# A change to a kernel

A Trainium2 kernel in raw Bass. Each change is traced through the code before it is run; then its result is given, and at the end why.

## The inputs

From the reference program:

~~~python
kernel_name = 'mk_decoder_preln_d1_seqx_r8_5eba38'
~~~

The reference program's inputs, by name, type and shape:

~~~text
x: float32 [2, 256, 512]
ctx_4096: float32 [2, 512, 512]
L0_attn_norm_w: float32 [512]
L0_attn_in_proj_w: float32 [18560, 512]
L0_attn_conv_w: float32 [10240, 4]
L0_attn_conv_b: float32 [10240]
L0_attn_dt_bias: float32 [128]
L0_attn_A_log: float32 [128]
L0_attn_Dp: float32 [128]
L0_attn_gnorm_w: float32 [8192]
L0_attn_out_proj_w: float32 [512, 8192]
L0_xattn_x1_scale: float32 [1]
L0_xattn_x1_zp: float32 [1]
L0_xattn_x2_scale: float32 [1]
L0_xattn_x2_zp: float32 [1]
L0_ffn_W: float32 [512, 512]
L0_ffn_b: float32 [512]
L0_ffn_A: float32 [512, 32]
L0_ffn_Bmat: float32 [32, 512]
L0_ffn_LiMEs: float32 [8, 32]
~~~

## The kernel

This version passes the check below. Parts that the changes do not touch are left out, as marked.

~~~python
import concourse.bass as bass
from concourse import mybir
from contextlib import ExitStack
D = 512
B, S = 2, 256
T = B * S
P = 128
TT = T // P
KT = D // P
HEADS, HD, GROUPS = 128, 64, 8
INNER = HEADS * HD
PAIRS = INNER // P
PPG = PAIRS // GROUPS
TAPS = 4
W_IN = 2 * KT * P
W_ALL = W_IN + D
N_PAR = 8
W_ROW = W_ALL + N_PAR
BC_W = 2 * KT * P
BC_ROW = BC_W + 2 * (TAPS + 1)
CTX = 512
EXPERTS, RANK = 8, 32
GATE = RANK + EXPERTS
MJ = S + P
EPS, EPS_RMS, EPS_G = 1e-5, 1e-5, 1e-5
CENTRE = 128.0
ROUND = 1.5 * 2.0 ** 23
OUT_SCALE = 16.0 / RANK
WARM_UP = 40
NEVER = -3.0e38
def late(count):
    return not isinstance(count, int) or count > 0
def build(nc, x_d, ctx_d, wdt_d, dtpar_d, normw_d, wmain_d, wbc_d, quant_d, wffn_d, ffnb_d,
          gate_d, bmat_d, limes_d, limest_d, out_d):
    f32, f32r, bf16 = mybir.dt.float32, mybir.dt.float32r, mybir.dt.bfloat16
    ALU, ACT, AX = mybir.AluOpType, mybir.ActivationFunctionType, mybir.AxisListType
    ds = bass.ds
    with ExitStack() as ctx:
        def sb(name, shape, dt=f32):
            return ctx.enter_context(nc.sbuf_tensor(name, shape, dt))
        def sem(name):
            return ctx.enter_context(nc.semaphore(name))
        cs_dram = nc.dram_tensor("cs_rows", [HEADS, T], f32).ap()
# ... lines 44 to 122 left out
        def ctxq(n):
            return ctx_raw[:, n - 1, :].bitcast(bf16)[:, 0:D] if n else ctx_first[:]
        def wffn(k, lower):
            if k < 2:
                return (wbc_lo if lower else wbc_hi)[:, k * D:(k + 1) * D]
            return (wffn_lo if lower else wffn_hi)[:, (k - 2) * D:(k - 1) * D]
        ps_out = ctx.enter_context(nc.psum_tensor("ps_out", [P, TT, D], f32))
        ps_h = ctx.enter_context(nc.psum_tensor("ps_h", [P, T], f32))
        ps_z = ctx.enter_context(nc.psum_tensor("ps_z", [P, T], f32))
        ps_y = ctx.enter_context(nc.psum_tensor("ps_y", [P, T], f32))
        ps_t = ctx.enter_context(nc.psum_tensor("ps_t", [P, T], f32))
# ... lines 134 to 146 left out
        dve_conv, dve_convbc, dve_hiddt = sem("dve_conv"), sem("dve_convbc"), sem("dve_hiddt")
# ... lines 148 to 152 left out
        pool_sq, pool_rstd = sem("pool_sq"), sem("pool_rstd")
# ... lines 154 to 163 left out
        def slots(eng, slot):
            for k in range(PPG):
                slot(eng, k, 0, k, True, False)
            with eng.Fori(1, GROUPS - 1) as g:
                for k in range(PPG):
                    slot(eng, PPG * g + k, g, k, False, False)
            for k in range(PPG):
                slot(eng, PPG * (GROUPS - 1) + k, GROUPS - 1, k, False, True)
        block = ctx.enter_context(nc.Block())
        @block.sync
        def _(eng):
# ... lines 175 to 191 left out
            def slot(eng, s, g, k, first, last):
                r = k % 4
                if not (first and k < 2):
                    if late(s - 3):
                        eng.wait_ge(dve_ylo, s - 3)
# ... lines 197 to 222 left out
        def _(eng):
# ... lines 224 to 240 left out
            def split_in(r4, r2):
                eng.tensor_scalar(win_hi[:, r2, :], w_raw[:, r4, 0:W_IN], 1.0, 0.0, ALU.mult,
                                  ALU.add).then_inc(pool_win, 1)
            def split_out(r4):
                eng.tensor_scalar(wout_hi[:, r4, :], w_raw[:, r4, W_IN:W_ALL], 1.0, 0.0,
                                  ALU.mult, ALU.add).then_inc(pool_wout, 1)
            def lower_in(r4, r2, n):
                eng.wait_ge(pool_win, n)
                eng.tensor_tensor(win_lo[:, r2, :], w_raw[:, r4, 0:W_IN], win_hi[:, r2, :].bitcast(f32),
                                  ALU.subtract).then_inc(low_win, 1)
            def lower_out(r4, n):
                eng.wait_ge(pool_wout, n)
                eng.tensor_tensor(wout_lo[:, r4, :], w_raw[:, r4, W_IN:W_ALL], wout_hi[:, r4, :].bitcast(f32),
                                  ALU.subtract).then_inc(low_wout, 1)
            def lower_bc(n):
                eng.wait_ge(pool_wbc, n)
                eng.tensor_tensor(wbc_lo[:], bc_raw[:, 0:BC_W], wbc_hi[:].bitcast(f32),
                                  ALU.subtract).then_inc(low_wbc, 1)
# ... lines 259 to 270 left out
            def own_sums(s, r2):
                eng.tensor_copy(cs_own[:, r2], cs_tok[:, :, ds(2 * s, 2)]).then_inc(pool_own, 1)
            never = eng.to_reg(NEVER)
            def select(r2):
                blocks = csx[:, r2].rearrange("p b h m -> p (b h) m")
                for to, at in ((0, 0), (S, P)):
                    eng.affine_select(out=blocks[:, :, to:to + P], in_=blocks[:, :, at:at + P],
                                      compare_op=ALU.is_ge, fill=never, base=0, pattern=[[0, 2 * B], [1, P]],
                                      channel_multiplier=-1).then_inc(pool_sel, 1)
# ... lines 280 to 283 left out
            def slot(eng, s, g, k, first, last):
                r2, r4 = k % 2, k % 4
                n4 = (k + 1) % 4
                if not (last and k == PPG - 1):
                    eng.wait_ge(w_in[n4], 16 * (2 * g + (k + 1) // 4 + 1))
                    if first and 0 < k < 3:
# ... lines 290 to 292 left out
                if k == 4:
                    eng.wait_ge(bc_in, 16 * (g + 2))
                    eng.wait_ge(pe_bc, 2 * g + 2)
                if not (last and k == PPG - 1):
                    if late(s):
                        eng.wait_ge(act_exp, s)
                    own_sums(s + 1, 1 - r2)
                if not (last and k == PPG - 1):
                    split_in(n4, (k + 1) % 2)
                    split_out(n4)
# ... lines 303 to 309 left out
                sum_squares(s, g, k, first)
                if k == 1 and not first:
                    eng.wait_ge(dve_ms, g)
                    eng.tensor_tensor(rstd[:], ms[:], half_neg[:], ALU.pow).then_inc(pool_rstd, 1)
            def sum_squares(s, g, k, first):
                if k == 1 or (first and k == 0):
                    return
                eng.wait_ge(act_sq, s)
                if k == 2:
                    if late(g):
                        eng.wait_ge(pe_ss, g)
                    eng.tensor_tensor(sqacc[:], sq[:, 0, :], sq[:, 1, :], ALU.add).then_inc(pool_sq, 1)
                else:
                    eng.wait_ge(pool_sq, (PPG - 1) * g + k - 2 if k else (PPG - 1) * (g - 1) + PPG - 2)
                    eng.tensor_tensor(sqacc[:], sqacc[:], sq[:, (k - 1) % 2, :], ALU.add).then_inc(pool_sq, 1)
# ... lines 325 to 329 left out
            def root(r, t):
                eng.wait_ge(ln_var, TT * r + t + 1)
                eng.tensor_tensor(lnr[:, r, t:t + 1], lnv[:, r, t:t + 1], half_neg[:, 0:1],
                                  ALU.pow).then_inc(ln_root, 1)
            def shift(t):
                eng.wait_ge(c_sum, 2)
                eng.wait_ge(r_add, t + 1)
                eng.tensor_tensor(qscaled[:, t, :], qscaled[:, t, :], ctxsum[:, t // 2, :], ALU.add).then_inc(x_shift, 1)
            def add_bias(t):
                eng.wait_ge(ffn_in, 64)
                eng.wait_ge(ln_out, TT + t + 1)
                eng.tensor_tensor(acc[:, t, :], acc[:, t, :], biasb[:], ALU.add).then_inc(bias_add, 1)
# ... lines 342 to 361 left out
        def _(eng):
# ... lines 363 to 371 left out
            def tap_bc(which, g, bank, out):
                base = BC_W + which * (TAPS + 1)
                eng.wait_ge(pe_bc, 2 * g + which + 1)
                if late(2 * g):
                    eng.wait_ge(act_bc, 2 * g + which)
                eng.activation(out, bank[:], ACT.Identity, bias=bc_raw[:, base + TAPS:base + TAPS + 1],
                               scale=bc_raw[:, base + TAPS - 1:base + TAPS]).then_inc(act_tapbc, 1)
            def silu_bc(which, g, src):
                eng.wait_ge(dve_convbc, 6 * g + 3 * which + 3)
                if late(2 * g):
                    eng.wait_ge(pe_cb, 2 * g)
                eng.activation(bcT[:, which, :], src, ACT.Silu).then_inc(act_bc, 1)
            def tap(s, g, k):
                r4 = k % 4
                eng.wait_ge(pe_hid, s + 1)
                eng.wait_ge(w_in[r4], 16 * (2 * g + k // 4 + 1))
                if late(s):
                    eng.wait_ge(act_hid, s)
                eng.activation(conv[:], ps_h[:], ACT.Identity, bias=w_raw[:, r4, W_ALL + 4:W_ALL + 5],
                               scale=w_raw[:, r4, W_ALL + 3:W_ALL + 4]).then_inc(act_tap, 1)
# ... lines 392 to 397 left out
            def slot(eng, s, g, k, first, last):
# ... lines 399 to 410 left out
                if k == 0:
                    tap_bc(1, g, ps_z, conv_bc[:])
                    silu_bc(1, g, conv_bc[:])
                if k == PPG - 1 and not last:
                    tap_bc(0, g + 1, ps_z, conv_bc[:])
                    silu_bc(0, g + 1, conv_bc[:])
# ... lines 417 to 419 left out
                finish_y(s, g, k, first)
                if not (last and k == PPG - 1):
                    decays(s + 1, k + 1)
                if first:
# ... lines 424 to 426 left out
            def decays(s, k):
                r2 = k % 2
                eng.wait_ge(pool_own, s + 1)
                eng.wait_ge(pool_sel, 2 * s + 2)
                if late(s - 1):
                    eng.wait_ge(pe_y, s - 1)
                for b in range(B):
                    for h in range(2):
                        for t, lo, n in ((2 * b, 0, S), (2 * b + 1, S, P)):
                            done = eng.activation(decay[:, r2, b, h, lo:lo + n], csx[:, r2, b, h, lo:lo + n],
                                                  ACT.Exp, bias=cs_own[:, r2, t, h:h + 1])
                done.then_inc(act_exp, 1)
            def hidden(s, k):
                eng.wait_ge(dve_conv, 3 * s + 3)
                if late(s - 1):
                    eng.wait_ge(dve_v, s - 1)
                eng.activation(hidT[:, k % 2, :], conv[:], ACT.Silu).then_inc(act_hid, 1)
            def gates(s, k):
                eng.wait_ge(pe_gate, s + 1)
                if late(s - 1):
                    eng.wait_ge(dve_yg, s - 1)
                eng.activation(gate[:, k % 2, :], ps_z[:], ACT.Silu).then_inc(act_gate, 1)
            def scale_context(k):
                if k == 0:
                    eng.wait_ge(ctx_in, 16)
                    eng.wait_ge(dve_half, 6)
                eng.activation(ctx_raw[:, k, :], ctx_raw[:, k, :], ACT.Identity, bias=qpar[:, 3:4],
                               scale=qinv[:, 1:2]).then_inc(act_ctx, 1)
            def finish_y(s, g, k, first):
                q2, q4 = (k - 1) % 2, (k - 1) % 4
                eng.wait_ge(dve_yg, s)
                if late(s - 2):
                    eng.wait_ge(pe_out, s - 2)
                eng.activation(y_hi[:, q2, :], yg[:, q2, :], ACT.Copy,
                               scale=w_raw[:, q4, W_ALL + 6:W_ALL + 7]).then_inc(act_yhi, 1)
                if not (first and k < 3):
                    gs, ks = (g, k - 3) if k >= 3 else (g - 1, k - 3 + PPG)
                    eng.wait_ge(pool_sq, (PPG - 1) * gs + max(ks, 1))
                eng.activation(sq[:, q2, :], yg[:, q2, :], ACT.Square).then_inc(act_sq, 1)
# ... lines 466 to 469 left out
            def column_sums(b):
                eng.wait_ge(c_mm, b + 1)
                eng.wait_ge(act_exp, PAIRS)
                eng.activation(ctxsum[:, b, :], work[2 + b][:], ACT.Identity, bias=qcon[:, 3:4],
                               scale=qcon[:, 0:1]).then_inc(c_sum, 1)
            def shifted(t):
                eng.wait_ge(x_mm, t + 1)
                eng.activation(rowsum[:, t:t + 1], ps_out[:, t, D // 2:D // 2 + 1], ACT.Copy,
                               scale=qcon[:, 1:2]).then_inc(r_sum, 1)
                eng.wait_ge(r_sum, t + 1)
                eng.wait_ge(q_round, t + 1)
                eng.activation(qscaled[:, t, :], work[t][:], ACT.Identity, bias=rowsum[:, t:t + 1]).then_inc(r_add, 1)
            def scaled(t):
                eng.wait_ge(ln_out, t + 1)
                eng.wait_ge(act_exp, PAIRS)
                eng.activation(qscaled[:, t, :], normed[:, t, :], ACT.Identity, bias=qpar[:, 1:2],
                               scale=qinv[:, 0:1]).then_inc(q_scaled, 1)
            def q_turned(t):
                eng.wait_ge(q_tr, t + 1)
                eng.wait_ge(dve_v, PAIRS)
                eng.activation(qT[:, t, :], ps_out[:, t, :].bitcast(bf16)[:, 0:D], ACT.Copy).then_inc(q_copy, 1)
            def n_upper(t):
                eng.wait_ge(n_tr, t + 1)
                eng.activation(xT_hi[:, t, :], ps_out[:, t, :], ACT.Copy).then_inc(n_hi, 1)
# ... lines 494 to 514 left out
            def gate_copy(t):
                eng.wait_ge(g_mm, t + 1)
                eng.activation(zh[:, t * P:(t + 1) * P], ps_out[0:GATE, t, 0:P], ACT.Copy).then_inc(g_copy, 1)
# ... lines 518 to 533 left out
        def _(eng):
            n_pre = [0]
            def pre(ins):
                n_pre[0] += 1
                ins.then_inc(pre_dve, 1)
# ... lines 539 to 577 left out
            def convolve(out, src, w, done, count):
                src_b = src.rearrange("p (b t) -> p b t", b=B)
                out_b = out.rearrange("p (b t) -> p b t", b=B)
                for n, back in enumerate((1, 2, 3)):
                    if n:
                        eng.wait_ge(done, count + n)
                    eng.scalar_tensor_tensor(out=out_b[:, :, back:], in0=src_b[:, :, 0:S - back],
                                             scalar=w[:, TAPS - 1 - back:TAPS - back], in1=out_b[:, :, back:],
                                             op0=ALU.mult, op1=ALU.add).then_inc(done, 1)
            def conv_group(which, g, bank, out):
                base = BC_W + which * (TAPS + 1)
                eng.wait_ge(act_tapbc, 2 * g + which + 1)
                convolve(out, bank[:], bc_raw[:, base:base + TAPS], dve_convbc, 6 * g + 3 * which)
# ... lines 591 to 604 left out
            def slot(eng, s, g, k, first, last):
                r2 = k % 2
                if not (first and k == 0):
                    scale_hidden(s, k)
                if k == 2 and not first:
                    add_group(g - 1)
                if k == PPG - 1 and not last:
                    conv_group(0, g + 1, ps_z, conv_bc[:])
                if k == 0:
# ... lines 614 to 616 left out
                if k == 0:
# ... lines 618 to 622 left out
                    eng.tensor_tensor(cbm[:, 0, :], ps_t[:, 0:MJ], causal[:], ALU.mult).then_inc(dve_cb, 1)
                if not (first and k == 0):
                    conv_hidden(s, k)
                if k == 1 and not first:
                    mean_squares(g - 1)
                if first and k == 1:
                    eng.wait_ge(pre_pool, 11 + TT)
                if not (first and k == 0):
                    combine(s, k)
                eng.wait_ge(act_exp, s + 1)
                if k == 0:
                    eng.wait_ge(dve_cb, 2 * g + 2)
                eng.tensor_tensor(decay[:, r2], decay[:, r2], cbm[:].unsqueeze(2).broadcast_to([P, B, 2, MJ]),
                                  ALU.mult).then_inc(dve_m, 1)
                if not (first and k == 0):
                    lower_y(s, k)
                if first and k == 0:
# ... lines 640 to 644 left out
            def conv_hidden(s, k):
                eng.wait_ge(act_tap, s + 1)
                convolve(conv[:], ps_h[:], w_raw[:, k % 4, W_ALL:W_ALL + TAPS], dve_conv, 3 * s)
            def constants():
                eng.wait_ge(qpar_in, 16)
                for n in range(2):
                    eng.reciprocal(qinv[:, n:n + 1], qpar[:, 2 * n:2 * n + 1]).then_inc(dve_half, 1)
                    eng.tensor_scalar(qcon[:, n:n + 1], qpar[:, 2 * n + 1:2 * n + 2], -1.0, CENTRE, ALU.mult,
                                      ALU.add).then_inc(dve_half, 1)
                eng.tensor_tensor(qcon[:, 2:3], qpar[:, 0:1], qpar[:, 2:3], ALU.mult).then_inc(dve_half, 1)
                eng.wait_ge(dve_half, 5)
                eng.tensor_scalar(qcon[:, 3:4], qcon[:, 0:1], qcon[:, 1:2], float(CTX), ALU.mult,
                                  ALU.mult).then_inc(dve_half, 1)
            def quantise_context(k):
                x = ctx_raw[:, k, :]
                eng.wait_ge(act_ctx, k + 1)
                eng.tensor_scalar(x, x, 0.0, 255.0, ALU.max, ALU.min).then_inc(dve_ctx, 1)
                eng.wait_ge(dve_ctx, 2 * k + 1)
                eng.tensor_scalar(ctxq(k), x, ROUND, -(ROUND + CENTRE), ALU.add, ALU.add).then_inc(dve_ctx, 1)
            def scale_hidden(s, k):
                q2 = (k - 1) % 2
                eng.wait_ge(pe_tr, s)
                if late(s - 2):
                    eng.wait_ge(pe_y, s - 2)
                own = dt_tok[:, :, ds(2 * (s - 1), 2)].unsqueeze(3).broadcast_to([P, TT, 2, HD])
                eng.tensor_tensor(hid_dt[:, q2].rearrange("p t (h c) -> p t h c", h=2),
                                  ps_t[:].rearrange("p (t h c) -> p t h c", t=TT, h=2), own,
                                  ALU.mult).then_inc(dve_hiddt, 1)
# ... lines 673 to 685 left out
            def lower_y(s, k):
                q2, q4 = (k - 1) % 2, (k - 1) % 4
                eng.wait_ge(act_yhi, s)
                eng.scalar_tensor_tensor(out=y_lo[:, q2, :], in0=yg[:, q2, :],
                                         scalar=w_raw[:, q4, W_ALL + 6:W_ALL + 7],
                                         in1=y_hi[:, q2, :].bitcast(f32), op0=ALU.mult,
                                         op1=ALU.subtract).then_inc(dve_ylo, 1)
            def mean_squares(g):
                eng.wait_ge(pe_ss, g + 1)
                eng.tensor_scalar(ms[:], ps_t[:, 0:TT], 1.0 / (INNER // GROUPS), EPS_G, ALU.mult,
                                  ALU.add).then_inc(dve_ms, 1)
            def add_group(g):
                eng.wait_ge(pool_rstd, g + 1)
                eng.wait_ge(pe_out, PPG * (g + 1))
                for t in range(TT):
                    add_tile(t)
            def add_tile(t):
                eng.scalar_tensor_tensor(out=acc[:, t, :], in0=ps_out[:, t, :], scalar=rstd[:, t:t + 1],
                                         in1=acc[:, t, :], op0=ALU.mult, op1=ALU.add).then_inc(dve_acc, 1)
            slots(eng, slot)
            scale_hidden(PAIRS, 0)
            combine(PAIRS, 0)
            lower_y(PAIRS, 0)
            eng.wait_ge(pe_ss, GROUPS)
            eng.tensor_reduce(ms[:], ps_t[:, 0:2 * TT].rearrange("p (n t) -> p t n", t=TT), AX.X, ALU.add).then_inc(dve_half, 1)
            eng.wait_ge(dve_half, 7)
            eng.tensor_scalar(ms[:], ms[:], 1.0 / (INNER // GROUPS), EPS_G, ALU.mult, ALU.add).then_inc(dve_ms, 1)
            eng.tensor_reduce(odd[:], ident[:].rearrange("p (n two) -> p n two", two=2)[:, :, 1], AX.X,
                              ALU.add).then_inc(dve_half, 1)
            eng.wait_ge(pool_rstd, GROUPS)
            eng.wait_ge(pe_out, PAIRS)
            def variance(r, t):
                eng.bn_stats(stats[:, t, :], acc[:, t, :]).then_inc(ln_step, 1)
                eng.wait_ge(ln_step, 2 * (TT * r + t) + 1)
                eng.bn_aggr(mv[:, t, :], stats[:, t, :]).then_inc(ln_step, 1)
                eng.wait_ge(ln_step, 2 * (TT * r + t) + 2)
                eng.tensor_scalar(lnv[:, r, t:t + 1], mv[:, t, 1:2], EPS, None, ALU.add).then_inc(ln_var, 1)
            def norm(r, t):
                eng.wait_ge(ln_root, TT * r + t + 1)
                if r:
                    eng.wait_ge(q_scaled, t + 1)
                eng.tensor_scalar(normed[:, t, :], acc[:, t, :], mv[:, t, 0:1], lnr[:, r, t:t + 1],
                                  ALU.subtract, ALU.mult).then_inc(ln_out, 1)
            def last_group(t):
                add_tile(t)
                eng.wait_ge(dve_acc, TT * (GROUPS - 1) + t + 1)
                variance(0, t)
            def quantise(t):
                eng.wait_ge(q_scaled, t + 1)
                eng.tensor_scalar(qscaled[:, t, :], qscaled[:, t, :], 0.0, 255.0, ALU.max, ALU.min).then_inc(q_step, 1)
                eng.wait_ge(q_step, t + 1)
                eng.tensor_scalar(qround[:, t, :], qscaled[:, t, :], ROUND, -(ROUND + CENTRE), ALU.add,
                                  ALU.add).then_inc(q_round, 1)
            def cross(t):
                eng.wait_ge(x_shift, t + 1)
                eng.scalar_tensor_tensor(out=acc[:, t, :], in0=qscaled[:, t, :], scalar=qcon[:, 2:3],
                                         in1=acc[:, t, :], op0=ALU.mult, op1=ALU.add).then_inc(x_add, 1)
                eng.wait_ge(x_add, t + 1)
                variance(1, t)
            def n_lower(t):
                eng.wait_ge(n_hi, t + 1)
                eng.tensor_tensor(xT_lo[:, t, :], ps_out[:, t, :], xT_hi[:, t, :].bitcast(f32),
                                  ALU.subtract).then_inc(n_lo, 1)
            last_group(0)
            last_group(1)
            norm(0, 0)
            last_group(2)
            norm(0, 1)
            quantise(0)
            last_group(3)
            norm(0, 2)
            quantise(1)
            norm(0, 3)
            quantise(2)
            quantise(3)
            cross(0)
            cross(1)
            norm(1, 0)
            cross(2)
            norm(1, 1)
            n_lower(0)
            cross(3)
            norm(1, 2)
            n_lower(1)
            norm(1, 3)
            n_lower(2)
            eng.wait_ge(bst_done, 1)
            eng.tensor_tensor(bst[RANK:2 * RANK, :], bmat, bst[0:RANK, :].bitcast(f32), ALU.subtract).then_inc(bstlo_done, 1)
            n_lower(3)
            n_mix = [0]
            def mix(ins):
                n_mix[0] += 1
                ins.then_inc(mix_dve, 1)
            def settle():
                eng.wait_ge(mix_dve, n_mix[0])
            hs, dl, lg, ex, pr, df, sg, wt, ab = (ffn_small[:, i] for i in range(9))
            wide = [P, TT, EXPERTS]
            eng.wait_ge(mix_pe, 1)
            eng.wait_ge(h_turned, 1)
            mix(eng.tensor_tensor(hs, ps_out[:, 2, 0:TT * EXPERTS].rearrange("p (t e) -> p t e", t=TT),
                                  biasb[:, 0:EXPERTS].unsqueeze(1).broadcast_to(wide), ALU.add))
            mix(eng.tensor_copy(dl, ps_out[:, 3, 0:TT * EXPERTS].rearrange("p (t e) -> p t e", t=TT)))
            settle()
            for n, src in enumerate((hs, dl)):
                mix(eng.scalar_tensor_tensor(out=(ab, wt)[n], in0=src, scalar=-1.0, in1=src, op0=ALU.mult, op1=ALU.max))
            settle()
            for n in range(2):
                mix(eng.tensor_reduce(ffn_one[:, 2, n:n + 1], (ab, wt)[n], AX.XY, ALU.max))
            settle()
            eng.wait_ge(dve_half, 8)
            mix(eng.tensor_scalar(ffn_one[:, 0, 0:2], ffn_one[:, 2, 0:2], odd[:], None, ALU.mult))
            assert n_mix[0] == MIX_ABS
            eng.wait_ge(mix_pool, 1)
            mix(eng.tensor_scalar(ffn_one[:, 3, 0:2], ffn_one[:, 1, 0:2], 1e-6, None, ALU.max))
            settle()
            mix(eng.reciprocal(ffn_one[:, 4, 0:2], ffn_one[:, 3, 0:2]))
            settle()
            mix(eng.tensor_scalar(hs, hs, ffn_one[:, 4, 0:1], 0.5, ALU.mult, ALU.mult))
            mix(eng.tensor_scalar(dl, dl, ffn_one[:, 4, 1:2], 0.5, ALU.mult, ALU.mult))
            settle()
            mix(eng.tensor_tensor(hs, hs, dl, ALU.add))
            settle()
            mix(eng.tensor_reduce(ffn_one[:, 5, :], hs, AX.X, ALU.max))
            settle()
            mix(eng.tensor_tensor(lg, hs, ffn_one[:, 5, :].unsqueeze(2).broadcast_to(wide), ALU.subtract))
            assert n_mix[0] == MIX_LOGITS
            eng.wait_ge(mix_act, 1)
            mix(eng.tensor_reduce(ffn_one[:, 6, :], ex, AX.X, ALU.add))
            settle()
            mix(eng.reciprocal(ffn_one[:, 7, :], ffn_one[:, 6, :]))
            settle()
            mix(eng.tensor_tensor(pr, ex, ffn_one[:, 7, :].unsqueeze(2).broadcast_to(wide), ALU.mult))
            settle()
            for t in range(TT):
                mix(eng.max(ab[:, t, :], pr[:, t, :]))
            settle()
            mix(eng.tensor_tensor(df, pr, ab[:, :, 1:2].broadcast_to(wide), ALU.subtract))
            assert n_mix[0] == MIX_THRESH
            eng.wait_ge(mix_act, 2)
            mix(eng.tensor_scalar(sg, sg, 1.0, None, ALU.add))
            settle()
            mix(eng.reciprocal(sg, sg))
            settle()
            mix(eng.tensor_tensor(wt, pr, sg, ALU.mult))
            settle()
            mix(eng.tensor_reduce(ffn_one[:, 5, :], wt, AX.X, ALU.add))
            settle()
            mix(eng.tensor_scalar(ffn_one[:, 5, :], ffn_one[:, 5, :], 1e-9, None, ALU.add))
            settle()
            mix(eng.reciprocal(ffn_one[:, 6, :], ffn_one[:, 5, :]))
            settle()
            mix(eng.tensor_tensor(wt, wt, ffn_one[:, 6, :].unsqueeze(2).broadcast_to(wide), ALU.mult))
            assert n_mix[0] == MIX_WT
            eng.wait_ge(mix_pe, 3)
            mix(eng.scalar_tensor_tensor(out=zp, in0=zh[0:RANK, :], scalar=OUT_SCALE, in1=ps_out[0:RANK, 0, :],
                                         op0=ALU.mult, op1=ALU.mult))
            assert n_mix[0] == MIX_ZP
            eng.wait_ge(mix_act, 4)
            mix(eng.tensor_tensor(zst[2 * RANK:3 * RANK, :], zp, zst[0:RANK, :].bitcast(f32), ALU.subtract))
            for t in range(TT):
                eng.wait_ge(d_mm, t + 1)
                eng.wait_ge(bias_add, t + 1)
                eng.tensor_tensor(acc[:, t, :], acc[:, t, :], work[t][:], ALU.add).then_inc(y_done, 1)
        @block.tensor
        def _(eng):
            mm = nc.tensor.matmul
            def tr(out, src, n=P):
                return nc.tensor.transpose(out, src, ident[:n, :n])
            def keep_up(bank, n):
                for _ in range(n):
                    mm(bank[:, 0:P], identb[:], identb[:], start=True, stop=True)
            eng.wait_ge(pre_pool, 9)
            keep_up(ps_t, WARM_UP)
            for t in range(TT):
                eng.wait_ge(pre_dve, DVE_H - TT + t + 1)
                for k in range(KT):
                    last = tr(ps_out[:, k, t * P:(t + 1) * P], hnorm[:, t, k * P:(k + 1) * P])
                    if t == TT - 1:
                        last.then_inc(pre_pe, 1)
            def project(out, w_hi, w_lo, done):
                n = 0
                for w, h in ((w_hi, hT_hi), (w_hi, hT_lo), (w_lo, hT_hi)):
                    for k in range(KT):
                        last = mm(out, w[:, k * P:(k + 1) * P], h[:, k, :], start=n == 0, stop=n == 3 * KT - 1)
                        n += 1
                last.then_inc(done, 1)
            for k in range(KT):
                eng.wait_ge(pre_act, 2 + k)
                mm(ps_h[:], wdt_hi[:, k * P:(k + 1) * P], hT_hi[:, k, :], start=k == 0, stop=False)
            eng.wait_ge(pre_dve, DVE_H)
            for k in range(KT):
                mm(ps_h[:], wdt_lo[:, k * P:(k + 1) * P], hT_hi[:, k, :], start=False, stop=False)
            for k in range(KT):
                eng.wait_ge(pre_dve, DVE_H + k + 1)
                last = mm(ps_h[:], wdt_hi[:, k * P:(k + 1) * P], hT_lo[:, k, :], start=False, stop=k == KT - 1)
            last.then_inc(pre_pe, 1)
            eng.wait_ge(low_wbc, 1)
            project(ps_z[:], wbc_hi[:, 0:KT * P], wbc_lo[:, 0:KT * P], pe_bc)
            def start_up():
                project(ps_y[:], wbc_hi[:, KT * P:], wbc_lo[:, KT * P:], pe_bc)
                eng.wait_ge(pre_dve, DVE_CS)
                for n, src in enumerate((dtT, csT)):
                    for t in range(TT):
                        last = tr(ps_out[:, n, t * P:(t + 1) * P], src[:, t * P:(t + 1) * P])
                    last.then_inc(pre_pe, 1)
                eng.wait_ge(dve_convbc, 3)
                project(ps_z[:], win_hi[:, 0, KT * P:], win_lo[:, 0, KT * P:], pe_gate)
            def slot(eng, s, g, k, first, last):
                r2 = k % 2
                eng.wait_ge(low_win, s + 1)
                if late(3 * s):
                    eng.wait_ge(dve_conv, 3 * s)
                if first and k == 0:
                    eng.wait_ge(pre_dve, DVE_V)
                project(ps_h[:], win_hi[:, r2, 0:KT * P], win_lo[:, r2, 0:KT * P], pe_hid)
                if first and k == 0:
                    start_up()
                if not (first and k == 0):
                    scan_heads(s, k)
                if k == 0:
                    eng.wait_ge(act_bc, 2 * g + 2)
                    if late(s):
                        eng.wait_ge(act_gate, s)
                    for b, bank in ((1, ps_y if first else ps_z), (0, ps_t)):
                        q = b * S
                        mm(bank[:, 0:S], bcT[:, 0, q:q + P], bcT[:, 1, q:q + S], start=True, stop=True)
                        mm(bank[:, S:MJ], bcT[:, 0, q + P:q + S], bcT[:, 1, q + P:q + S], start=True,
                           stop=True).then_inc(pe_cb, 1)
                if k == 1 and not first:
                    sum_channels(g - 1)
                if not (first and k == 0):
                    eng.wait_ge(act_gate, s)
                    if k == 0:
                        eng.wait_ge(dve_cb, 2 * g + 1)
                    if k == PPG - 1 and not last:
                        eng.wait_ge(dve_convbc, 6 * (g + 1) + 3)
                    project(ps_z[:], win_hi[:, r2, KT * P:], win_lo[:, r2, KT * P:], pe_gate)
                if not (first and k < 2):
                    project_out(s, g, k)
                eng.wait_ge(act_hid, s + 1)
                if k == 0:
                    eng.wait_ge(dve_cb, 2 * g + 2)
                if k == 1 and not first:
                    eng.wait_ge(dve_ms, g)
                for t in range(TT):
                    done = tr(ps_t[:, t * P:(t + 1) * P], hidT[:, r2, t * P:(t + 1) * P])
                done.then_inc(pe_tr, 1)
                if k >= PPG - 2 and not last:
                    which = k - (PPG - 2)
                    eng.wait_ge(low_wbc, g + 2)
                    eng.wait_ge(act_gate, s + 1)
                    project(ps_z[:], wbc_hi[:, which * KT * P:(which + 1) * KT * P],
                            wbc_lo[:, which * KT * P:(which + 1) * KT * P], pe_bc)
            def scan_heads(s, k):
                q2 = (k - 1) % 2
                eng.wait_ge(dve_hiddt, s)
                eng.wait_ge(dve_m, s)
                if late(s - 1):
                    eng.wait_ge(dve_v, s - 1)
                for b in range(B):
                    for src, lo, n in ((2 * b, 0, S), (2 * b + 1, S, P)):
                        for h in range(2):
                            done = mm(ps_y[h * HD:(h + 1) * HD, (b + 1) * S - n:(b + 1) * S],
                                      hid_dt[:, q2, src, h * HD:(h + 1) * HD], decay[:, q2, b, h, lo:lo + n],
                                      start=lo == 0, stop=lo > 0)
                done.then_inc(pe_y, 1)
            def project_out(s, g, k):
                pair, q2, q4 = (k - 2) % PPG, (k - 2) % 2, (k - 2) % 4
                eng.wait_ge(dve_ylo, s - 1)
                for t in range(TT):
                    if k == 2 and late(TT * g):
                        eng.wait_ge(dve_acc, TT * (g - 1) + t + 1)
                    for n, (y, w) in enumerate(((y_hi, wout_hi), (y_hi, wout_lo), (y_lo, wout_hi))):
                        done = mm(ps_out[:, t, :], y[:, q2, t * P:(t + 1) * P], w[:, q4, :],
                                  start=pair == 0 and n == 0, stop=pair == PPG - 1 and n == 2)
                done.then_inc(pe_out, 1)
            def sum_channels(g):
                eng.wait_ge(pool_sq, (PPG - 1) * (g + 1))
                for t in range(TT):
                    done = mm(ps_t[:, t:t + 1], sqacc[:, t * P:(t + 1) * P], ones[:], start=True, stop=True)
                done.then_inc(pe_ss, 1)
            slots(eng, slot)
            scan_heads(PAIRS, 0)
            project_out(PAIRS, GROUPS, 0)
            eng.wait_ge(pool_sq, (PPG - 1) * GROUPS - 1)
            eng.wait_ge(dve_hiddt, PAIRS)
            for t in range(TT):
                mm(ps_t[:, t:t + 1], sqacc[:, t * P:(t + 1) * P], ones[:], start=True, stop=True)
            eng.wait_ge(low_wout, PAIRS)
            project_out(PAIRS + 1, GROUPS, 1)
            eng.wait_ge(act_sq, PAIRS)
            for t in range(TT):
                done = mm(ps_t[:, TT + t:TT + t + 1], sq[:, (PAIRS - 1) % 2, t * P:(t + 1) * P], ones[:],
                          start=True, stop=True)
            done.then_inc(pe_ss, 1)
            eng.wait_ge(dve_ctx, 2 * PPG)
            eng.wait_ge(dve_v, PAIRS)
            eng.wait_ge(dve_ms, GROUPS)
            for b in range(B):
                for k in range(KT):
                    done = mm(work[2 + b][:], onesb[:], ctxq(b * KT + k), start=k == 0, stop=k == KT - 1)
                done.then_inc(c_mm, 1)
            def products(out, lower, upper, t, passes=(0, 1, 2)):
                for n in passes:
                    x, part = ((xT_hi, upper), (xT_hi, lower), (xT_lo, upper))[n]
                    for k in range(KT):
                        mm(out, x[:, t, k * P:(k + 1) * P], part(k), start=n == 0 and k == 0,
                           stop=n == 2 and k == KT - 1)
            def turn_rounded(t):
                eng.wait_ge(q_round, t + 1)
                eng.wait_ge(dve_acc, TT * (GROUPS - 1) + t + 1)
                bank = ps_out[:, t, :].bitcast(bf16)
                for k in range(KT):
                    done = nc.tensor.transpose(bank[:, k * P:(k + 1) * P], qround[:, t, k * P:(k + 1) * P], identb[:])
                done.then_inc(q_tr, 1)
            def cross(t):
                eng.wait_ge(q_copy, t + 1)
                for k in range(KT):
                    turned = qT[:, t, k * P:(k + 1) * P]
                    mm(work[t][:], turned, ctxq(t // 2 * KT + k), start=k == 0, stop=k == KT - 1)
                    done = mm(ps_out[:, t, D // 2:D // 2 + 1], turned, onesb[:, 0:1], start=k == 0, stop=k == KT - 1)
                done.then_inc(x_mm, 1)
            def turn_normed(t):
                eng.wait_ge(ln_out, TT + t + 1)
                for k in range(KT):
                    done = tr(ps_out[:, t, k * P:(k + 1) * P], normed[:, t, k * P:(k + 1) * P])
                done.then_inc(n_tr, 1)
            def gate_columns(t):
                eng.wait_ge(n_lo, t + 1)
                eng.wait_ge(gate_low, 1)
                n = 0
                for w, x in ((gate_hi, xT_hi), (gate_hi, xT_lo), (gate_lo, xT_hi)):
                    for k in range(KT):
                        done = mm(ps_out[0:GATE, t, 0:P], w[:, k, :], x[:, t, k * P:(k + 1) * P], start=n == 0,
                                  stop=n == 3 * KT - 1)
                        n += 1
                done.then_inc(g_mm, 1)
            def ffn(t, passes=(0, 1, 2)):
                eng.wait_ge(x_add, t + 1)
                eng.wait_ge(low_wbc, GROUPS + 2)
                products(work[t][:], lambda k: wffn(k, True), lambda k: wffn(k, False), t, passes)
            keep_up(work[0], 2 * WARM_UP)
            for t in range(TT):
                turn_rounded(t)
                if t >= 2:
                    eng.wait_ge(c_sum, t - 1)
                keep_up(work[t], WARM_UP // 5)
                cross(t)
            eng.wait_ge(r_add, 1)
            keep_up(work[0], WARM_UP // 3)
            turn_normed(0)
            keep_up(work[0], WARM_UP // 3)
            turn_normed(1)
            gate_columns(0)
            ffn(0, (0,))
            turn_normed(2)
            gate_columns(1)
            turn_normed(3)
            gate_columns(2)
            ffn(0, (1,))
            gate_columns(3)
            eng.wait_ge(g_copy, TT)
            for t in range(TT):
                done = nc.tensor.transpose(ps_out[:, 2, t * EXPERTS:(t + 1) * EXPERTS], zh[RANK:GATE, t * P:(t + 1) * P],
                                           ident[RANK:GATE, RANK:GATE])
            done.then_inc(h_turned, 1)
            for t in range(TT):
                done = mm(ps_out[:, 3, t * EXPERTS:(t + 1) * EXPERTS], zh[0:RANK, t * P:(t + 1) * P], limesT[:],
                          start=True, stop=True)
            done.then_inc(mix_pe, 1)
            ffn(0, (2,))
            ffn(1)
            ffn(2)
            ffn(3, (0,))
            eng.wait_ge(mix_dve, MIX_WT)
            for t in range(TT):
                done = tr(ps_out[0:EXPERTS, 1, t * P:(t + 1) * P], ffn_small[:, 7, t, :])
            done.then_inc(mix_pe, 1)
            eng.wait_ge(mix_act, 3)
            anchors = wT.rearrange("e (a two) -> e a two", two=2)[:, :, 1:2].broadcast_to([EXPERTS, T // 2, 2])
            mm(ps_out[0:RANK, 0, :], limes[:], anchors, start=True, stop=True).then_inc(mix_pe, 1)
            ffn(3, (1, 2))
            eng.wait_ge(mix_dve, MIX_ZP + 1)
            eng.wait_ge(mix_act, 5)
            eng.wait_ge(bstlo_done, 1)
            eng.wait_ge(bst_done, 2)
            for t in range(TT):
                mm(work[t][:], zst[:, t * P:(t + 1) * P], bst, start=False, stop=True,
                   skip_group_check=True).then_inc(d_mm, 1)
DVE_VAR = 2 * TT + 2
DVE_H = DVE_VAR + 1 + TT
DVE_HT = DVE_H + KT
DVE_R = DVE_HT + TT + 1
DVE_V = DVE_R + 1
DVE_ABS = DVE_V + 1
DVE_ONEP = DVE_ABS + 1
DVE_CS = DVE_ONEP + 4 + B
PE_DT = KT + 1
PE_TOK = PE_DT + 2
ACT_TOK = KT + 6
MIX_ABS = 7
MIX_LOGITS = MIX_ABS + 7
MIX_THRESH = MIX_LOGITS + 3 + TT + 1
MIX_WT = MIX_THRESH + 7
MIX_ZP = MIX_WT + 1
def lay_out(i):
    import numpy as np
    a = {k: np.asarray(x) for k, x in i.items()}
    def by_width(w):
        return w.T.reshape(KT, P, -1).transpose(1, 0, 2)
    win, conv_w, conv_b = a["L0_attn_in_proj_w"], a["L0_attn_conv_w"], a["L0_attn_conv_b"]
    gates, hidden = win[:INNER], win[INNER:2 * INNER]
    gn = GROUPS * P
    rows_b, rows_c = win[2 * INNER:2 * INNER + gn], win[2 * INNER + gn:2 * INNER + 2 * gn]
    rows_dt = win[2 * INNER + 2 * gn:]
    wout = a["L0_attn_out_proj_w"].T
    d_ch = np.repeat(a["L0_attn_Dp"], HD)
    gnorm = a["L0_attn_gnorm_w"]
    wmain = np.zeros((PAIRS, P, W_ROW), np.float32)
    for s in range(PAIRS):
        c = slice(s * P, (s + 1) * P)
        wmain[s, :, 0:KT * P] = by_width(hidden[c]).reshape(P, -1)
        wmain[s, :, KT * P:W_IN] = by_width(gates[c]).reshape(P, -1)
        wmain[s, :, W_IN:W_ALL] = wout[c]
        wmain[s, :, W_ALL:W_ALL + TAPS] = conv_w[c]
        wmain[s, :, W_ALL + 4] = conv_b[c]
        wmain[s, :, W_ALL + 5] = d_ch[c]
        wmain[s, :, W_ALL + 6] = gnorm[c]
    wbc = np.zeros((GROUPS, P, BC_ROW), np.float32)
    for g in range(GROUPS):
        c = slice(g * P, (g + 1) * P)
        for n, rows in enumerate((rows_b, rows_c)):
            at = BC_W + n * (TAPS + 1)
            cc = slice(INNER + n * gn + g * P, INNER + n * gn + (g + 1) * P)
            wbc[g, :, n * KT * P:(n + 1) * KT * P] = by_width(rows[c]).reshape(P, -1)
            wbc[g, :, at:at + TAPS] = conv_w[cc]
            wbc[g, :, at + TAPS] = conv_b[cc]
    return {
# ... lines 1124 to 1134 left out
def kernel(**inputs):
# ... lines 1136 to 1141 left out
    for name, a in lay_out(inputs).items():
        a = np.ascontiguousarray(a)
        arrays[f"in_{name}"] = a
        args.append(nc.dram_tensor(f"in_{name}", a.shape, mb.dt.from_np(a.dtype), kind="ExternalInput").ap())
    args.append(nc.dram_tensor("out_x", (B, S, D), mb.dt.float32, kind="ExternalOutput").ap())
# ... lines 1147 to 1150 left out
~~~

## The check

Each version is built for the chip and then run in the instruction-level simulator with its race detector on. The run must end, and the outputs must be finite and agree with the reference within bounds. A version can fail by a data race, a semaphore race, a deadlock, NaN or inf, wrong values, a read of memory that it has not written, or a refusal by the build. The simulator fills memory that was never written with NaN and refuses most reads of bytes that still belong to an earlier tile. The race detector takes semaphore waits and drains, with what follows from them, as order. Queue order serves between TensorE's matmuls and transposes, except in the row-tile case below; on another engine it does not order a compute instruction's write after an earlier compute instruction's read, whatever the distance. It also counts as data races, when nothing orders them, two engines on one PSUM bank and 32-partition quadrant, reads included; two matmuls from different row tiles of one tiling mode into one bank and quadrant; and two Pool instructions in which different Q7 cores both read or both write the same 16 partitions, the cores being counted from each operand's start partition. A wait on an engine's compute instruction covers its earlier compute instructions. Most reads of SBUF or PSUM bytes last written under another tensor's name are refused, padding included.

## Change 1, to the kernel above

~~~diff
--- before.py
+++ after.py
@@ -900,7 +900,7 @@
                 project(ps_h[:], win_hi[:, r2, 0:KT * P], win_lo[:, r2, 0:KT * P], pe_hid)
                 if first and k == 0:
                     start_up()
-                if not (first and k == 0):
+                if k == 0 and not first:
                     scan_heads(s, k)
                 if k == 0:
                     eng.wait_ge(act_bc, 2 * g + 2)
@@ -920,6 +920,8 @@
                     if k == PPG - 1 and not last:
                         eng.wait_ge(dve_convbc, 6 * (g + 1) + 3)
                     project(ps_z[:], win_hi[:, r2, KT * P:], win_lo[:, r2, KT * P:], pe_gate)
+                if k > 0:
+                    scan_heads(s, k)
                 if not (first and k < 2):
                     project_out(s, g, k)
                 eng.wait_ge(act_hid, s + 1)
~~~

### Trace

1. The diff has two hunks, both in the TensorE `slot`.
 - Hunk 1: `scan_heads(s, k)` before the group products now runs only under `k == 0 and not first`.
 - Hunk 2: for `k > 0` the same call runs after the gate `project` into `ps_z` and before `project_out`.
 - Touched: `ps_y`, reads of `hid_dt` and `decay`, increment `pe_y`, and the waits on `dve_hiddt`, `dve_m` and `dve_v`. No operand or shape changes.

2. Call count. For g = 0, k = 0 is skipped and k = 1..7 take the new place. Later groups take k = 0 in the old place and k = 1..7 in the new. In the last group, `last` is true but `first` is false, so k = 0 still scans. Every s from 1 to 63 scans once and `PAIRS` follows in the epilogue. `pe_y` totals 64 in the same order.

3. Can the later scan close a wait cycle? At s = 3, the gate product waits `act_gate` 3, from `gates(2)`, which waits `pe_gate` 3 and `dve_yg` 1. Both come from earlier slots' work. At k = 7, s = 7, it also waits `dve_convbc` 9. That is `conv_group(0, 1)`, which DVE issues before `combine` and which waits `act_tapbc` 3, fed by `pe_bc` 3 from PE slot 6. None of these printed waits needs `pe_y` 7. ACT's lines around them are partly left out, so its exact placement stays unseen, but the printed chain does not close a cycle.

4. Does `ps_z` lose protection? The scan waits named no reader of `ps_z`. The gate product keeps `act_gate` s against the ACT read of the previous gates, `dve_cb` 2g+1 at k = 0, and `dve_convbc` at k = 7. Those lines stand beside it unchanged.

5. Does `ps_y` lose protection? `scan_heads` carries its own waits: `dve_v` s-1 for the previous readers, `dve_m` s for `decay`, `dve_hiddt` s for `hid_dt`. At s = 1, `dve_m` 1 follows the DVE product with `cbm`, so the causal products have left `ps_y`. This one closes with the call's own lines.

6. What did the old position's waits cover for the instructions now ahead of it? At k = 1 in a later group, `sum_channels(g - 1)` now precedes the scan. It writes `ps_t[:, t:t + 1]` for t = 0..3. Previously `eng.wait_ge(dve_hiddt, s)` stood before it on the same engine. Now its only own wait is `eng.wait_ge(pool_sq, (PPG - 1) * (g + 1))`, with the argument g-1.

7. Take g = 1, k = 1, s = 9. PE slot 8 ended with transposes of the hidden values into all of `ps_t`, raising `pe_tr` to 9. DVE slot 9 begins with `scale_hidden(9, 1)`: it waits `pe_tr` 9, reads `ps_t[:]` and raises `dve_hiddt` to 9. PE slot 9 waits `low_win` 10 and `dve_conv` 27, projects into `ps_h`, then waits `pool_sq` 7 and writes `ps_t`.

8. Does `pool_sq` 7 imply `dve_hiddt` 9? Group 0's seven increments come from s = 2..7 and s = 8. The seventh waits `act_sq` 8, from `finish_y(8, ...)`, which waits `dve_yg` 8, from `combine(8, 0)` in DVE slot 8. That precedes `scale_hidden(9, 1)` on DVE. The answer is no.

9. Does another wait supply it? `dve_conv` 27 is `conv_hidden(8, 0)`, also DVE slot 8. `low_win` 10 comes from splitting weights for slot 9, which Pool's printed slot places in slot 8; part of that slot is left out, yet the printed lines reach no DVE slot 9 work. `pe_tr` 9 orders only the transposes before the read, not the read before the new matmuls. So TensorE's write of columns 0..3 and DVE's read of the same bytes are unordered.

10. The effect is also a bank conflict: `ps_t` is one 2 KiB bank. The Trainium skill's PSUM page says that TensorE writing and VectorE reading one bank and quadrant at once raise a collision. An early write would also replace four hidden values before scaling. The epilogue still states `eng.wait_ge(dve_hiddt, PAIRS)` before its like writes to `ps_t`; the slot path no longer has that cover. The case recurs for g = 2..7.

11. Other k = 1 work: the later transposes still follow `dve_ms` g and now the scan's `dve_hiddt`, so they stay ordered. Ranking: the unordered `ps_t` access at s = 9 holds on the printed waits whatever the schedule, and comes before any comparison of values. The forecast is a data race on `ps_t` between `sum_channels` and `scale_hidden`.

Verdict before the run: it fails with a data race (chance of passing: 4 in 100).

### Result

The version failed with a data race.

~~~text
PsumBankConflict: PSUM bank conflict (core 0): PE WRITE(ps_t) and the earlier DVE READ(ps_t) both use PSUM bank 7, partitions 0-31, and nothing orders them: the earlier instruction is DVE instruction #136 and engine PE is only synchronized with DVE instructions through #133.
Prior Instruction I-2198 : DVE TensorTensor out=[dt.float32@hid_dt_set:[[1024, 128], [1, 512]]] in=[dt.float32@ps_t_set:[[512, 128], [1, 512]], dt.float32@dt_tok_set:R[DVE_tmp_2203][[512, 128], [128, 4], [1, 2], [0, 64]]] op=AluOpType.mult  update:S[dve_hiddt]++1
Current Instruction I-3527 :  PE Matmult wait:S[pool_sq]>=R[PE_tmp_3524] out=[dt.float32@ps_t_set:[[512, 128], [1, 1]]] in=[dt.float32@ones_set:[[1, 128], [1, 1]], dt.float32@sqacc_set:[[512, 128], [1, 128]]] start_tensor_calc=True stop_tensor_calc=True tile_size=(128, 128) tile_position=(0, 0) 
~~~

## Trying a fix

Steps 6 to 9 found this: I-2198 is the `scale_hidden` read, DVE #136; I-3527 is the `sum_channels` write, whose `pool_sq` wait leaves PE synchronized only through #133. The repair can restore `dve_hiddt` s ahead of `sum_channels`; the epilogue's like writes already have it.

~~~diff
--- before.py
+++ after.py
@@ -913,4 +913,5 @@
                            stop=True).then_inc(pe_cb, 1)
                 if k == 1 and not first:
+                    eng.wait_ge(dve_hiddt, s)
                     sum_channels(g - 1)
                 if not (first and k == 0):
~~~

The added wait makes DVE finish reading `ps_t` before TensorE writes columns 0 to 3, in every later group. It closes no cycle: `scale_hidden(s, 1)` needs `pe_tr` s and `pe_y` s-2, both from earlier TensorE slots, and the unedited kernel waited at this very place. The scan stays after the gate product. The remaining risk is an order through `dve_m` that the later gate product lost in left-out lines. Chance of passing: 90 in 100.

The patched version passed the check.

The run confirms that the restored `dve_hiddt` wait suffices under the check; the patched version was not run on a chip. It cures the fault with the order that the change lost, and the later scan stays. At k = 1 of each later group it holds `sum_channels`, and with it the gate product behind it on the queue, until `scale_hidden` is done, as the kernel before change 1 did. Inside `sum_channels(g)`, a wait for `dve_hiddt` at `PPG * (g + 1) + 1` would name the same count.

## Why change 1 failed

Two engines on one PSUM bank and quadrant need an order between them, reads included: the check demands it, and the Trainium skill's PSUM page states it for the chip. Before the change, `eng.wait_ge(dve_hiddt, s)` inside `scan_heads` gave that order to `sum_channels` behind it. A chip would be exposed too: that page says such an overlap raises `PSUM_COLLISION`, and columns 0..3 could be overwritten before they are read.

The trace in hindsight. Steps 6 to 9 decided it: the lost `dve_hiddt` wait, and the check that `pool_sq` 7 and `dve_conv` 27 stop at DVE slot 8.

Step 10 says the write "would also replace four hidden values"; four columns in 128 partitions are 512 values, four in each partition.

The patched version keeps the scan in its later place for k > 0, which settles under the check the doubts of steps 3 to 5 on a wait cycle, `ps_z` and `ps_y`. Step 3 (ACT's `slot`), steps 5 and 8 (the body of `combine`) and step 9 (Pool's `slot`) rested partly on left-out lines. The message shows one pair of accesses; the recurrence for g = 2..7 follows from the loop and was not shown by a run.

To carry over. When a call that contains waits moves later on its queue, list the instructions it moved past and check for each buffer they read or write whether one of those waits was the only order against another engine's conflicting access. On one PSUM bank and quadrant two reads conflict as well.
